# A change to a kernel

A Trainium2 kernel in raw Bass. Each change is traced through the code before it is run; then its result is given, and at the end why.

## The inputs

From the reference program:

~~~python
kernel_name = 'mk_xattn_ffn_d1_seqx_r4_665f51'
~~~

The reference program's inputs, by name, type and shape:

~~~text
x: float32 [16, 256, 256]
ctx_1024: float32 [16, 256, 256]
L0_xattn_Wq: float32 [256, 256]
L0_xattn_bq: float32 [256]
L0_xattn_Wk: float32 [256, 256]
L0_xattn_bk: float32 [256]
L0_xattn_Wv: float32 [256, 256]
L0_xattn_bv: float32 [256]
L0_ffn_Wg: float32 [256, 8]
L0_ffn_W1: float32 [8, 256, 1024]
L0_ffn_b1: float32 [8, 1024]
L0_ffn_W2: float32 [8, 1024, 256]
L0_ffn_b2: float32 [8, 256]
~~~

## The kernel

This version passes the check below. Parts that the changes do not touch are left out, as marked.

~~~python
import math
from contextlib import ExitStack
import numpy as np
import concourse.bass as bass
from concourse import mybir
F32 = mybir.dt.float32
F16 = mybir.dt.float16
BF16 = mybir.dt.bfloat16
I32 = mybir.dt.int32
ALU = mybir.AluOpType
ACT = mybir.ActivationFunctionType
AX = mybir.AxisListType
P = 128
def build(nc, x_d, ctx_d, wq_d, bq_d, wk_d, bk_d, wv_d, bv_d, wg_d, w1_d, b1_d, w2_d, b2_d, out_d):
    B, S, D = x_d.shape
    E, _, FF = w1_d.shape
    N = B * S
    K = max(N * 2 // E, 1)
    NT = N // P
    TP = 4
    NP = NT // TP
    PAIR = TP * P
    DC = D // P
    FC = FF // P
    KT = K // P
    SC = S // P
    EPS = 1e-5
    XS = 4.0
    AS = 16.0
    QS = XS * AS
    PS = 4096.0
    LIFT = PS * QS
    FS = 256.0
    SCORE = 1.0 / (XS * QS * math.sqrt(D))
    HI_ROUNDS, LO_ROUNDS = 8, 7
    LO_BITS = 2 * LO_ROUNDS
    STEP = [float(4 ** (HI_ROUNDS - 1 - r)) for r in range(HI_ROUNDS)] + [4.0 ** -(r + 1) for r in range(LO_ROUNDS)]
    ROUNDS = len(STEP)
    HOTS = 4
    KEEP = 5
    EARLY = 4
    ST_X1 = 4
    NOWHERE = float(N)
    LAST = B * S // P // 4 - 2
    with ExitStack() as stack:
        def sb(name, shape, dt=F32):
            return stack.enter_context(nc.sbuf_tensor(name, shape, dt))
        def sem(name):
            return stack.enter_context(nc.semaphore(name))
        rows_d = nc.dram_tensor("rows_d", [N, D + E], F32).ap()
# ... lines 51 to 54 left out
        onesf = sb("onesf", [P, P])
        pick = sb("pick", [P, E])
        order16 = sb("order16", [P, 4, P], BF16)
        iota16 = sb("iota16", [P, P, NT], BF16)
        iota8 = sb("iota8", [P, NT, KT])
        tileno = sb("tileno", [P, NT, KT])
        partno = sb("partno", [P, 1])
        mhalf = sb("mhalf", [P, TP])
        eps = sb("eps", [P, TP])
        act_tick = sb("act_tick", [P, 1]); dve_tick = sb("dve_tick", [P, 4]); pool_tick = sb("pool_tick", [P, KT + 1])
        w_hi = sb("w_hi", [P, DC, D], F16)
        w_lo = sb("w_lo", [P, DC, D], F16)
        wg = sb("wg", [P, DC, E])
        wgc = sb("wgc", [P, DC, E])
# ... lines 69 to 81 left out
        xn = sb("xn", [P, TP, D])
        xn2 = sb("xn2", [P, 2, TP, D])
        xrow = sb("xrow", [P, TP, 2, D], F16)
        st1 = sb("st1", [P, 2, 6]); st2 = sb("st2", [P, 2, 6]); st2L = sb("st2L", [P, 2, 2, 6])
        rstd1 = sb("rstd1", [P, TP]); nmr1 = sb("nmr1", [P, TP])
        rstd2 = sb("rstd2", [P, TP]); rstd2L = sb("rstd2L", [P, 2, TP]); nmr2L = sb("nmr2L", [P, 2, TP])
        xT = [sb(f"xT{i}", [P, DC, PAIR], F16) for i in "hl"]
        cT = [sb(f"cT{i}", [P, DC, PAIR], F16) for i in "hl"]
        gT = [sb(f"gT{i}", [P, DC, PAIR], F16) for i in "hl"]
# ... lines 91 to 95 left out
        logit = sb("logit", [P, NT, E])
        gate = sb("gate", [P, NT, E])
        HT = NT // 2
# ... lines 99 to 116 left out
        place = sb("place", [P, 2, NT, E])
        pos = sb("pos", [P, NT, E], I32)
        loi = sb("loi", [P, NT, E], I32); hii = sb("hii", [P, NT, E], I32)
        lo_e = sb("lo_e", [P, NT], BF16)
        hi_e = sb("hi_e", [P, NT])
        oneh = sb("oneh", [P, P, NT], BF16)
        inhi = sb("inhi", [P, NT, KT])
        val = sb("val", [P, NT, 2, KT], BF16)
        idp = sb("idp", [P, 2, KT])
# ... lines 126 to 149 left out
        bank = [stack.enter_context(nc.psum_tensor(f"bank{i}", [P, 2, 512], F32)) for i in range(4)]
        A_, B_, C_, D_ = bank
        rowT16 = [a.bitcast(F16)[:, 0:4 * P] for a in (C_[:, 0, :], C_[:, 1, :], D_[:, 1, :], C_[:, 0, :])]
        names = """ld_x0 ld_x1 ld_wqk ld_wv ld_wg ld_b ld_bv ld_b2 ld_c0 ld_c1 const0 const1 const2 const3 and_s same_s
            w_hi_s w_lo_s b_tr b_col wqk_tr wq_sum_s bq_s wq_off_s wqc_s wqc_hi wqc_lo wk_hi wk_lo
            m_mm m_hi m_lo u_mm ub_s wgc_s
            ln1_st ln1_var ln1_rstd ln1_mr ln1_nmr xn_rdy xbv wg_hi_s wg_lo_s
            x_tr x_hi x_lo c_tr c_hi c_lo g_mm g_hi g_lo v_mm v_hi v_lo
            s_mm s_max s_nb s_exp s_ri p_tr p_hi p_lo o_mm o_ev
            ln2_st ln2_var ln2_rstd late_st late_var late_rstd ln2_nmr xn2_pool xn2_rdy row_hi row_lo row_t st_x1 st_xn
            x2_tr x2_ev l_mm l_ev
            gate_r st_gate key_tr key_ev srch_c kint_s khi_s klo_s krel_s thr_s thr3_s srch_cmp srch_act srch_mm t12i_s tshl_s kth_s half_s
            kq_s kq_mm above_s tot_s pref_mm pos_a pos_s split_i early_s
# ... lines 163 to 167 left out
        def phase_a(body):
            for n in range(NP + 2):
                body(n, n)
        def runs(n, k, shift):
            return 0 <= k - shift < NP
        LD_X, LD_C = (s["ld_x0"], s["ld_x1"]), (s["ld_c0"], s["ld_c1"])
        def landed(n):
            return 16 * (n // 2 + 1)
        def half(a, h):
            return a[:, :, h * 2 * P:(h + 1) * 2 * P]
        def by_half(b, h):
            return b[:, h, :].rearrange("p (c k) -> p c k", c=2)
        def tiles(n):
            return bass.ds(n * TP, TP)
# ... lines 182 to 195 left out
            def body(n, k):
                if n + 2 < NP:
                    sp.wait_ge(s["c_tr"], n + 1)
                    sp.dma_start(ctx[:, n % 2], cv[:, tiles(n + 2), :]).then_inc(LD_C[n % 2], 16)
                    sp.wait_ge(s["ln1_st"], 2 * (n + 1))
                    sp.dma_start(xres[:, tiles(n + 2), :], xv[:, tiles(n + 2), :]).then_inc(LD_X[n % 2], 16)
                if k == 3:
                    sp.dma_start(w1r[:, :, :], w1_d[0].rearrange("(c p) f -> p c f", p=P)).then_inc(s["ld_w1"], 16)
                if k == NP - 2:
                    sp.dma_start(w2r[:, :, :], w2_d[0].rearrange("(c p) f -> p c f", p=P)).then_inc(s["ld_w2"], 16)
                if runs(n, k, 2):
                    sp.wait_ge(s["row_lo"], TP * (n - 1))
                    if n - 2 < LAST:
                        if n >= 3:
                            sp.wait_ge(s["l_mm"], n - 2)
                        for t in range(TP):
                            sp.dma_start_transpose(x2T[:, :, t * P:(t + 1) * P], xrow[:, t].rearrange("p a d -> p (a d)")).then_inc(s["row_t"], 16)
                    sp.dma_start(rv[:, tiles(n - 2), 0:D], xrow[:].rearrange("p t a d -> p t (a d)").bitcast(F32)).then_inc(s["st_xn"], 16)
# ... lines 214 to 230 left out
            def next_w1(e):
                sp.wait_ge(s["w1_lo_s"], 4 * e)
                sp.dma_start(w1r[:, :, :], w1_d[e].rearrange("(c p) f -> p c f", p=P)).then_inc(s["ld_w1"], 16)
# ... lines 234 to 246 left out
        def _(pool):
# ... lines 248 to 263 left out
            pool.iota(tileno[:], [[1, NT], [0, KT]], base=0, channel_multiplier=0,
                      allow_small_or_imprecise_dtypes=True).then_inc(s["const2"], 1)
            pool.iota(partno[:], [[0, 1]], base=0, channel_multiplier=1,
                      allow_small_or_imprecise_dtypes=True).then_inc(s["const2"], 1)
            pool.memset(lift[:], math.log(LIFT)).then_inc(s["const2"], 1)
            def pairs_of(a, h=None):
                v4 = a[:].rearrange("p (a b) -> p a b", a=2)
                return v4 if h is None else v4[:, h:h + 1]
            def ln1_scale(n):
                pool.wait_ge(s["ln1_st"], 2 * (n + 1))
                if n:
                    pool.wait_ge(s["xn_rdy"], TP * n)
                pool.tensor_scalar(pairs_of(rstd1), st1[:, :, 2:6:3], 1.0 / D, EPS, ALU.mult, ALU.add).then_inc(s["ln1_var"], 1)
                pool.wait_ge(s["ln1_var"], n + 1)
                pool.tensor_tensor(rstd1[:], rstd1[:], mhalf[:], ALU.pow).then_inc(s["ln1_rstd"], 1)
                pool.wait_ge(s["ln1_rstd"], n + 1)
                pool.tensor_tensor(pairs_of(nmr1), st1[:, :, 1:6:3], pairs_of(rstd1), ALU.mult).then_inc(s["ln1_mr"], 1)
                pool.wait_ge(s["ln1_mr"], n + 1)
                pool.tensor_scalar(nmr1[:], nmr1[:], -1.0, 1.0, ALU.mult, ALU.add).then_inc(s["ln1_nmr"], 1)
            def late_rstd(m):
                i = m - LAST
                pool.wait_ge(s["late_st"], 2 * (i + 1))
                pool.tensor_scalar(pairs_of(rstd2L[:, i]), st2L[:, i, :, 2:6:3], 1.0 / (D * XS * XS), EPS / (XS * XS), ALU.mult, ALU.add).then_inc(s["late_var"], 1)
                pool.wait_ge(s["late_var"], i + 1)
                pool.tensor_tensor(rstd2L[:, i], rstd2L[:, i], mhalf[:], ALU.pow).then_inc(s["late_rstd"], 1)
            def add_bv(n):
                pool.wait_ge(s["xn_rdy"], TP * (n + 1))
                pool.tensor_tensor(xres[:, tiles(n), :], xres[:, tiles(n), :], bv_bc[:].unsqueeze(1).broadcast_to([P, TP, D]), ALU.add).then_inc(s["xbv"], 1)
            def split_rows(m, meanwhile=None):
                if m >= 1:
                    pool.wait_ge(s["st_xn"], 16 * m)
                    pool.wait_ge(s["row_t"], 16 * TP * min(m, LAST))
                if m < LAST:
                    pool.tensor_copy(xrow[:, :, 0, :], xn2[:, m % 2]).then_inc(s["row_hi"], TP)
                else:
                    for t in range(TP):
                        pool.tensor_copy(xrow[:, t, 0, :], xn2[:, m % 2, t]).then_inc(s["row_hi"], 1)
                if meanwhile:
                    meanwhile(m + 1)
                pool.wait_ge(s["row_hi"], TP * (m + 1))
                if m < LAST:
                    pool.tensor_tensor(xrow[:, :, 1, :], xn2[:, m % 2], xrow[:, :, 0, :], ALU.subtract).then_inc(s["row_lo"], TP)
                else:
                    for t in range(TP):
                        pool.tensor_tensor(xrow[:, t, 1, :], xn2[:, m % 2, t], xrow[:, t, 0, :], ALU.subtract).then_inc(s["row_lo"], 1)
            def normed_rows(m):
                pool.wait_ge(s["ln2_st"], 2 * (m + 1))
                pool.tensor_scalar(pairs_of(rstd2), st2[:, :, 2:6:3], 1.0 / (D * XS * XS), EPS / (XS * XS), ALU.mult, ALU.add).then_inc(s["ln2_var"], 1)
                pool.wait_ge(s["ln2_var"], m + 1)
                pool.tensor_tensor(rstd2[:], rstd2[:], mhalf[:], ALU.pow).then_inc(s["ln2_rstd"], 1)
                pool.wait_ge(s["ln2_rstd"], m + 1)
                for t in range(TP):
                    pool.tensor_scalar(xn2[:, m % 2, t], xres[:, m * TP + t], st2[:, t // 2, 1 + 3 * (t % 2):2 + 3 * (t % 2)], rstd2[:, t:t + 1],
                                       ALU.subtract, ALU.mult).then_inc(s["xn2_pool"], 1)
                pool.wait_ge(s["xn2_pool"], TP * (m + 1))
                split_rows(m)
            pool.wait_ge(s["const1"], 5)
            ln1_scale(0)
            pool.iota(iota16[:], [[1, P], [0, NT]], base=0, channel_multiplier=0,
                      allow_small_or_imprecise_dtypes=True).then_inc(s["const3"], 1)
            ln1_scale(1)
            pool.wait_ge(s["ld_bv"], 16)
            add_bv(0)
            pool.tensor_copy(ident16[:], ident[:]).then_inc(s["ident16_s"], 1)
# ... lines 328 to 332 left out
            pool.memset(gain[:, 0:HI_ROUNDS + 2:HI_ROUNDS + 1, 3:4], 0.0)
            pool.memset(c128[:], 128.0).then_inc(s["srch_c"], 1)
            def body(n, k):
                if runs(n, k, -1) and k != 0:
                    ln1_scale(n + 1)
                if runs(n, k, 2) and n - 2 < LAST:
                    normed_rows(n - 2)
                if runs(n, k, -1):
                    add_bv(n + 1)
                if n == NP:
                    late_rstd(LAST)
                    pool.wait_ge(s["xn2_rdy"], TP)
                    split_rows(LAST, late_rstd)
                if n == NP + 1:
                    pool.wait_ge(s["xn2_rdy"], 2 * TP)
                    split_rows(LAST + 1)
# ... lines 349 to 387 left out
        def _(act):
            def hi(dst, src, mm, done, count, scale=1.0, bias=0.0, func=ACT.Identity):
                act.wait_ge(s[mm], count)
                act.activation(dst, src, func, bias=bias, scale=scale).then_inc(s[done], 1)
# ... lines 392 to 404 left out
            def x1_evict(m):
                for h in range(2):
                    act.wait_ge(s["x2_tr"], 2 * (m - LAST) + h + 1)
                    act.activation(half(x1T[m - LAST], h), by_half(C_, h), ACT.Copy).then_inc(s["x2_ev"], 1)
            def evict_v(n):
                if n < NP - 1:
                    act.wait_ge(s["v_mm"], n + 1)
                    act.activation(v[0][:, n % 2], D_[:].rearrange("p a (b d) -> p (a b) d", d=D), ACT.Identity).then_inc(s["v_hi"], 1)
                else:
                    for h in range(2):
                        act.wait_ge(s["v_mm"], n + 1 + h)
                        act.activation(v[0][:, n % 2, 2 * h:2 * h + 2], D_[:, h, :].rearrange("p (b d) -> p b d", d=D), ACT.Identity).then_inc(s["v_hi"], 1)
            def w1_hi(e, c):
                act.activation(w1[0][:, c], w1r[:, c], ACT.Copy, scale=FS).then_inc(s["w1_hi_s"], 1)
# ... lines 419 to 431 left out
            evict_v(0)
            def body(n, k):
                if runs(n, k, 0):
                    hi(xT[0][:], C_[:], "x_tr", "x_hi", n + 1, scale=XS)
                    if k == 0:
                        act.wait_ge(s["ub_s"], 1)
                    for c in range(DC):
                        act.wait_ge(s["g_mm"], DC * n + c + 1)
                        act.activation(gT[0][:, c, :], A_[:, c, :], ACT.Identity, bias=ub[:, c:c + 1]).then_inc(s["g_hi"], 1)
                if k == 0:
                    act.wait_ge(s["ld_wg"], 16)
                    act.activation(wg16[:, :, 0:E], wg[:], ACT.Copy, scale=AS).then_inc(s["wg_hi_s"], 1)
                    act.wait_ge(s["const2"], 5)
                if n == NP - 1:
                    evict_v(n)
                if runs(n, k, 1):
                    for h in range(2):
                        hi(half(pT[0], h), by_half(B_, h), "p_tr", "p_hi", 2 * (n - 1) + h + 1, scale=PS / LIFT)
                if runs(n, k, -1):
                    apply_ln1(n + 1)
                if runs(n, k, 0) and 0 < n < NP - 1:
                    evict_v(n)
                if runs(n, k, -1):
                    hi(cT[0][:], B_[:], "c_tr", "c_hi", n + 2, scale=XS)
                if n in (NP - 3, NP - 2):
                    act.wait_ge(s["ld_w1"], 16)
                    w1_hi(0, n - (NP - 3))
                if k >= NP:
                    x1_evict(n - 2)
                    if n == NP:
                        act.activation(act_tick[:], eps[:, 0:1], ACT.Sigmoid)
                    apply_ln2(n - 2)
                if runs(n, k, 0):
                    if k != 0:
                        act.wait_ge(s["p_tr"], 2 * n)
                        act.wait_ge(s["s_ri"], n)
                    for h in range(2):
                        act.wait_ge(s["s_max"], 2 * n + h + 1)
                        act.activation(nbias[:, 2 * h:2 * h + 2], nmax[:, 2 * h:2 * h + 2], ACT.Identity, bias=lift[:], scale=SCORE).then_inc(s["s_nb"], 1)
                        act.wait_ge(s["s_nb"], 2 * n + h + 1)
                        for t in range(2 * h, 2 * h + 2):
                            act.activation(prob[:, t, :], D_[:, t // 2, (t % 2) * S:(t % 2 + 1) * S], ACT.Exp,
                                           bias=nbias[:, t:t + 1], scale=SCORE,
                                           accum_out=rsum[:, t:t + 1]).then_inc(s["s_exp"], 1)
# ... lines 476 to 538 left out
        def _(dve):
            def stats(n, st, a, h):
                dve.bn_stats(st[:, h, :], xres[:, n * TP + 2 * h:n * TP + 2 * h + 2, :].rearrange("p t d -> p d t")).then_inc(s[a + "_st"], 1)
            def lo(dst, src, hi_, ready, count, done, scale=None):
                dve.wait_ge(s[ready], count)
                if scale is None:
                    dve.tensor_tensor(dst, src, hi_, ALU.subtract).then_inc(s[done], 1)
                else:
                    dve.scalar_tensor_tensor(dst, src, scale, hi_, ALU.mult, ALU.subtract).then_inc(s[done], 1)
# ... lines 548 to 559 left out
                dve.tensor_tensor(order16[:, 0], same16[:], before16[:], ALU.mult).then_inc(s["early_s"], 1)
                dve.tensor_copy(order16[:, 1:4], same16[:, :].unsqueeze(1).broadcast_to([P, 3, P])).then_inc(s["early_s"], 1)
# ... lines 562 to 580 left out
            lo(cT[1][:], C_[:], cT[0][:], "c_hi", 1, "c_lo", XS)
            lo(m_w[1][:].rearrange("p c d -> p (c d)"), A_[:, 0, :], m_w[0][:].rearrange("p c d -> p (c d)"), "m_hi", 1, "m_lo", 1.0 / AS)
            def small_results():
                dve.wait_ge(s["u_mm"], 2)
                dve.tensor_scalar(ub[:], A_[:, 1, P:P + DC], XS, None, ALU.mult).then_inc(s["ub_s"], 1)
                dve.scalar_tensor_tensor(wgc[:], A_[:, 1, 2 * P:2 * P + E].unsqueeze(1).broadcast_to([P, DC, E]), -1.0 / D, wg[:],
                                         ALU.mult, ALU.add).then_inc(s["wgc_s"], 1)
                dve.wait_ge(s["ub_s"], 1)
            def body(n, k):
                def next_stats():
                    dve.wait_ge(s["ln1_nmr"], n + 1)
                    dve.wait_ge(LD_X[(n + 1) % 2], landed(n + 1))
                    for h in range(2):
                        stats(n + 1, st1, "ln1", h)
                def low_v():
                    if n < NP - 1:
                        lo(v[1][:, n % 2], D_[:].rearrange("p a (b d) -> p (a b) d", d=D), v[0][:, n % 2], "v_hi", n + 1, "v_lo")
                    else:
                        for h in range(2):
                            lo(v[1][:, n % 2, 2 * h:2 * h + 2], D_[:, h, :].rearrange("p (b d) -> p b d", d=D),
                               v[0][:, n % 2, 2 * h:2 * h + 2], "v_hi", n + 1 + h, "v_lo")
                def x1_stats(h):
                    m = n - 1
                    if m < LAST:
                        if h == 0 and n >= 2:
                            dve.wait_ge(s["xn2_pool"], TP * (n - 1))
                        st, name = st2, "ln2_st"
                    else:
                        st, name = st2L[:, m - LAST], "late_st"
                    dve.wait_ge(s["o_ev"], TP * m + 2 * h + 2)
                    dve.bn_stats(st[:, h, :], xres[:, m * TP + 2 * h:m * TP + 2 * h + 2, :].rearrange("p t d -> p d t")).then_inc(s[name], 1)
# ... lines 612 to 616 left out
                    dve.scalar_tensor_tensor(n2, st2L[:, i, :, 1:6:3], -1.0, r2, ALU.mult, ALU.mult).then_inc(s["ln2_nmr"], 1)
# ... lines 618 to 623 left out
                def add_attended(t):
                    if t % 2 == 0:
                        dve.wait_ge(s["o_mm"], TP * (n - 1) + t + 2)
                    xt = xres[:, (n - 1) * TP + t]
                    dve.scalar_tensor_tensor(xt, A_[:, t // 2, (t % 2) * D:(t % 2 + 1) * D], rinv[:, t:t + 1], xt,
                                             ALU.mult, ALU.add).then_inc(s["o_ev"], 1)
                def row_max():
                    for h in range(2):
                        dve.wait_ge(s["s_mm"], 2 * n + h + 1)
                        if n:
                            dve.wait_ge(s["s_nb"], 2 * n)
                        dve.tensor_reduce(nmax[:, 2 * h:2 * h + 2], D_[:, h, :].rearrange("p (b k) -> p b k", k=S), AX.X, ALU.max, negate=True).then_inc(s["s_max"], 1)
# ... lines 636 to 638 left out
                    small_results()
                    low_v()
                if runs(n, k, 0):
                    lo(xT[1][:], C_[:], xT[0][:], "x_hi", n + 1, "x_lo", XS)
                    for c in range(DC):
                        dve.wait_ge(s["g_hi"], DC * n + c + 1)
                        dve.scalar_tensor_tensor(gT[1][:, c, :], A_[:, c, :], ub[:, c:c + 1], gT[0][:, c, :],
                                                 ALU.add, ALU.subtract).then_inc(s["g_lo"], 1)
                if n == NP - 1:
                    low_v()
# ... lines 649 to 653 left out
                    dve.wait_ge(s["s_ri"], n)
                if runs(n, k, 0) and 0 < n < NP - 1:
                    low_v()
                if 0 <= n - 3 < LAST:
                    src = D_ if n == NP else C_
                    dve.wait_ge(s["l_mm"], n - 2)
                    dve.tensor_reduce(logit[:, tiles(n - 3), :], src[:, 0, 0:2 * TP * E].rearrange("p (t a e) -> p t e a", a=2, e=E),
                                      AX.X, ALU.add).then_inc(s["l_ev"], 1)
                if n == NP - 1:
                    row_max()
                if n == NP:
                    late_scale(LAST)
                if runs(n, k, 1):
                    dve.wait_ge(s["xbv"], n)
                    for t in range(TP):
                        add_attended(t)
                if runs(n, k, -1):
                    lo(cT[1][:], B_[:], cT[0][:], "c_hi", n + 2, "c_lo", XS)
                if runs(n, k, 0) and n < NP - 1:
                    row_max()
                if runs(n, k, 1):
                    for h in range(2):
                        x1_stats(h)
                if k == 0:
# ... lines 678 to 755 left out
            def places(e, first):
                if not first:
                    dve.wait_ge(s["id_mm"], e)
                dve.tensor_copy(lo_e[:], loi[:, :, bass.ds(e, 1)].rearrange("p t o -> p (t o)")).then_inc(s["lo_s"], 1)
                dve.tensor_copy(hi_e[:], hii[:, :, bass.ds(e, 1)].rearrange("p t o -> p (t o)")).then_inc(s["hie_s"], 1)
                dve.wait_ge(s["hie_s"], e + 1)
                dve.tensor_tensor(inhi[:], iota8[:], hi_e[:, :].unsqueeze(2).broadcast_to([P, NT, KT]), ALU.is_equal).then_inc(s["hi_s"], 1)
                dve.wait_ge(s["hi_s"], e + 1)
                dve.tensor_tensor(val[:, :, 0, :], inhi[:], tileno[:], ALU.mult).then_inc(s["val_s"], 1)
                dve.tensor_scalar(val[:, :, 1, :], inhi[:], partno[:, 0:1], None, ALU.mult).then_inc(s["val_s"], 1)
                dve.wait_ge(s["lo_s"], e + 1)
            def onehot(j):
                part = slice(NT // HOTS * j, NT // HOTS * (j + 1))
                dve.tensor_tensor(oneh[:, :, part], iota16[:, :, part], lo_e[:, part].unsqueeze(1).broadcast_to([P, P, NT // HOTS]),
                                  ALU.is_equal).then_inc(s["hot_s"], 1)
            def read_list(e, first, from_=D_):
                dve.wait_ge(s["id_mm"], e + 1)
                if not first:
                    dve.wait_ge(s["ids_s_"], e)
                dve.tensor_copy(idp[:], from_[:, 0, 0:2 * KT].rearrange("p (a t) -> p a t", a=2)).then_inc(s["id_ev"], 1)
# ... lines 776 to 793 left out
            def b1_of(e, first):
                if not first:
                    dve.wait_ge(s["h_hi"], 2 * FC * e)
                dve.tensor_copy(b1e[:], bcol[:, bass.ds(e * FC, FC)]).then_inc(s["b1e_s"], 1)
# ... lines 798 to 861 left out
        def _(pe):
# ... lines 863 to 872 left out
            def x_transposes(n):
                for h in range(2):
                    pe.wait_ge(s["xn_rdy"], TP * n + 2 * h + 2)
                    last = transposes(C_, xn, 2 * h, 2 * h + 2)
                last.then_inc(s["x_tr"], 1)
            def half_T(out, src, h):
                for t in range(2):
                    for c in range(2):
                        last = pe.transpose(out[:, h, (2 * c + t) * P:(2 * c + t + 1) * P],
                                            src[:, 2 * h + t, c * P:(c + 1) * P], ident[:])
                return last
            def keep_awake(out, moving, times):
                for _ in range(times):
                    pe.matmul(out, before16[:], moving, start=True, stop=True)
# ... lines 887 to 896 left out
            NR = NB1 + 2 * DC
# ... lines 898 to 908 left out
            def small_products():
                pe.wait_ge(s["b_col"], 1)
                for d in range(DC):
                    for e in range(DC):
                        last = pe.matmul(A_[:, 1, P + d:P + d + 1], wqc[:, e, d * P:(d + 1) * P], bcol[:, NB1 + DC + e:NB1 + DC + e + 1],
                                         start=e == 0, stop=e == DC - 1)
                last.then_inc(s["u_mm"], 1)
                pe.wait_ge(s["ld_wg"], 16)
                pe.wait_ge(s["const1"], 6)
                for d in range(DC):
                    last = pe.matmul(A_[:, 1, 2 * P:2 * P + E], onesf[:], wg[:, d, :], start=d == 0, stop=d == DC - 1)
                last.then_inc(s["u_mm"], 1)
            def project_g(n):
                pe.wait_ge(s["c_lo"], n + 1)
                if n == 0:
                    pe.wait_ge(s["m_lo"], 1)
                    pe.wait_ge(s["ub_s"], 1)
                    pe.wait_ge(s["wgc_s"], 1)
                if n >= 2:
                    pe.wait_ge(s["o_ev"], TP * (n - 1))
                for e in range(DC):
                    pairs(A_[:, e, :], lambda a, d: m_w[a][:, d, e * P:(e + 1) * P],
                          lambda b, d: cT[b][:, d, :], DC).then_inc(s["g_mm"], 1)
            def transpose_p(n):
                for h in range(2):
                    pe.wait_ge(s["s_exp"], TP * (n - 1) + 2 * h + 2)
                    half_T(B_, prob, h).then_inc(s["p_tr"], 1)
# ... lines 936 to 944 left out
            def router(m):
                pe.wait_ge(s["row_t"], 16 * TP * (m + 1))
                pe.wait_ge(s["wg_lo_s"], 1)
                to = C_
                if m + 3 < NP:
                    pe.wait_ge(s["x_lo"], m + 4)
                else:
                    pe.wait_ge(s["s_exp"], TP * NP)
                    to = D_
                for t in range(TP):
                    for c in range(2 * DC):
                        last = pe.matmul(to[:, 0, t * 2 * E:(t + 1) * 2 * E], x2T[:, c, t * P:(t + 1) * P], wg16[:, c % DC, :],
                                         start=c == 0, stop=c == 2 * DC - 1)
                last.then_inc(s["l_mm"], 1)
            def attend(n):
                pe.wait_ge(s["v_lo"], n if n < NP else n + 1)
                if n < NP:
                    pe.wait_ge(s["g_lo"], DC * (n + 1))
                for t in range(TP):
                    if t % 2 == 0:
                        pe.wait_ge(s["p_lo"], 2 * (n - 1) + t // 2 + 1)
                    pairs(A_[:, t // 2, (t % 2) * D:(t % 2 + 1) * D], lambda a, c: pT[a][:, c, t * P:(t + 1) * P],
                          lambda b, c: v[b][:, (n - 1) % 2, (t // SC) * SC + c, :], SC).then_inc(s["o_mm"], 1)
            def transpose_ctx(n):
                pe.wait_ge(LD_C[(n + 1) % 2], landed(n + 1))
                if n:
                    pe.wait_ge(s["p_lo"], 2 * n)
                transposes(B_, ctx[:, (n + 1) % 2], 0, TP).then_inc(s["c_tr"], 1)
            def score(n):
                pe.wait_ge(s["g_lo"], DC * (n + 1))
                pe.wait_ge(s["x_lo"], n + 1)
                for t in range(TP):
                    if t == 0 or n == NP - 1 and t == 2:
                        pe.wait_ge(s["v_lo"], n + 1 + t // 2)
                    b0 = (t // SC) * S
                    last = pairs(D_[:, t // 2, (t % 2) * S:(t % 2 + 1) * S], lambda a, e: xT[a][:, e, t * P:(t + 1) * P],
                                 lambda b, e: gT[b][:, e, b0:b0 + S], DC)
                    if t % 2 == 1:
                        last.then_inc(s["s_mm"], 1)
            def transpose_x(n):
                if n >= 3:
                    pe.wait_ge(s["l_ev"], n - 2)
                x_transposes(n + 1)
            def x1_transposes(m):
                pe.wait_ge(s["l_ev"] if m == LAST else s["x2_ev"], LAST - 1 if m == LAST else 2)
                for h in range(2):
                    pe.wait_ge(s["o_ev"], TP * m + 2 * h + 2)
                    half_T(C_, xres[:, m * TP:(m + 1) * TP], h).then_inc(s["x2_tr"], 1)
            def late_router(m, h):
                to = (D_[:, 1], B_[:, 0])[m - LAST]
                if m > LAST:
                    pe.wait_ge(s["p_lo"], 2 * NP)
                elif h == 0:
                    pe.wait_ge(s["s_exp"], TP * NP)
                pe.wait_ge(s["x2_ev"], 2 * (m - LAST) + h + 1)
                for t in range(2 * h, 2 * h + 2):
                    for d in range(DC):
                        last = pe.matmul(to[:, t * E:(t + 1) * E], x1T[m - LAST][:, d, t * P:(t + 1) * P], wgc[:, d, :],
                                         start=d == 0, stop=d == DC - 1)
                if h:
                    last.then_inc(s["l_mm"], 1)
            def body(n, k):
                if k == 0:
                    project_v(0)
                    small_products()
                    x_transposes(0)
                if runs(n, k, 0):
                    project_g(n)
                if runs(n, k, 1):
                    transpose_p(n)
                if runs(n, k, 0) and k != 0:
                    project_v(n)
                if n == NP:
                    x1_transposes(LAST)
                    late_router(LAST, 0)
                if 0 <= n - 3 < LAST:
                    router(n - 3)
                if n == NP - 1:
                    score(n)
                if runs(n, k, 1):
                    attend(n)
                if runs(n, k, -1):
                    transpose_ctx(n)
                if runs(n, k, 0) and n < NP - 1:
                    score(n)
                if runs(n, k, -1):
                    transpose_x(n)
                if n == NP:
                    x1_transposes(LAST + 1)
                    late_router(LAST + 1, 0)
                    late_router(LAST + 1, 1)
                    late_router(LAST, 1)
# ... lines 1037 to 1042 left out
            pe.wait_ge(s["half_s"], 1)
            pe.wait_ge(s["srch_c"], 1)
            pe.matmul(A_[:, 1, 3:4], same16[:], c128[:], start=True, stop=True, skip_group_check=True)
            for r in range(ROUNDS):
                if r:
                    pe.wait_ge(s["thr_s"], r)
                pe.matmul(A_[:, 1, 2:3], same16[:], c128[:], start=True, stop=False, skip_group_check=True)
                pe.wait_ge(s["srch_act"], r + 1)
                pe.matmul(A_[:, 1, 2:3], half16[:], cnt[:, 2:3], start=False, stop=False, skip_group_check=True)
                pe.wait_ge(s["srch_cmp"], 2 * (r + 1))
                pe.matmul(A_[:, 1, 0:2], same16[:], cnt[:, 0:2], start=False, stop=True, skip_group_check=True).then_inc(s["srch_mm"], 1)
            pe.wait_ge(s["kq_s"], 1)
            pe.wait_ge(s["key_ev"], 2)
            pe.matmul(A_[:, 0, 0:E], onesf[:], kth_q[:], start=True, stop=True).then_inc(s["kq_mm"], 1)
            pe.wait_ge(s["tot_s"], 4)
            pe.wait_ge(s["early_s"], 2)
            order = order16[:].rearrange("q a p -> q (a p)")
            for j in range(4):
                pe.matmul(B_[:, 0, j * P:], tot[:, j // 2, j % 2:j % 2 + 1].broadcast_to([P, P]), order[:, 0:(4 - j) * P],
                          start=j == 0, stop=False)
            pe.wait_ge(s["above_s"], 2)
            pe.matmul(B_[:, 0, :], before16[:], above[:].rearrange("p a t e -> p (a t e)"), start=False, stop=True).then_inc(s["pref_mm"], 1)
            def list_part(e, j):
                if j == 0:
                    pe.wait_ge(s["val_s"], 2 * (e + 1))
                pe.wait_ge(s["hot_s"], HOTS * e + j + 1)
                for t in range(NT // HOTS * j, NT // HOTS * (j + 1)):
                    last = pe.matmul(D_[:, 0, 0:2 * KT], oneh[:, :, t], val[:, t].rearrange("p a j -> p (a j)"),
                                     start=t == 0, stop=t == NT - 1)
                if j == HOTS - 1:
                    last.then_inc(s["id_mm"], 1)
            def list_of(e, first):
                if not first:
                    pe.wait_ge(s["id_ev"], e)
                for j in range(HOTS):
                    list_part(e, j)
            def row_transposes(t):
                pe.wait_ge(s[f"gat_{t}"], 16)
                if t == 3:
                    pe.wait_ge(s["ex0_act"], 1)
                for c in range(4):
                    last = pe.transpose(rowT16[t][:, c * P:(c + 1) * P], ex16[:, t, c * P:(c + 1) * P], ident16[:])
                last.then_inc(s["ex_tr"], 1)
            def early_unit(f, q):
                cols = slice(q * 256, (q + 1) * 256)
                return pairs(bank[f // 2][:, f % 2, cols], lambda a, c: w1[a][:, c, f * P:(f + 1) * P],
                             lambda b, c: exT[:, DC * b + c, cols], DC)
# ... lines 1090 to 1110 left out
                if next2:
                    list_of(e + 2, False)
            list_of(0, True)
            keep_awake(C_[:, 1, 0:2 * P], iota16[:].rearrange("p a t -> p (a t)")[:, 0:2 * P], 16)
            pe.wait_ge(s["id_ev"], 1)
            pe.wait_ge(s["ident16_s"], 1)
            list_part(1, 0)
            list_part(1, 1)
            row_transposes(0)
            list_part(1, 2)
            row_transposes(1)
            list_part(1, 3)
            pe.wait_ge(s["w1_lo_s"], 4)
            pe.wait_ge(s["ex0_act"], 1)
# ... lines 1125 to 1138 left out
INS = ["x", "ctx_1024", "L0_xattn_Wq", "L0_xattn_bq", "L0_xattn_Wk", "L0_xattn_bk", "L0_xattn_Wv", "L0_xattn_bv",
       "L0_ffn_Wg", "L0_ffn_W1", "L0_ffn_b1", "L0_ffn_W2", "L0_ffn_b2"]
def kernel(**inputs):
# ... lines 1142 to 1145 left out
    for name in INS:
        a = np.ascontiguousarray(inputs[name])
        arrays[f"in_{name}"] = a
        args.append(nc.dram_tensor(f"in_{name}", a.shape, mybir.dt.from_np(a.dtype), kind="ExternalInput").ap())
    out = nc.dram_tensor("out", inputs["x"].shape, F32, kind="ExternalOutput").ap()
# ... lines 1151 to 1154 left out
~~~

## The check

Each version is built for the chip and then run in the instruction-level simulator with its race detector on. The run must end, and the outputs must be finite and agree with the reference within bounds. A version can fail by a data race, a semaphore race, a deadlock, NaN or inf, wrong values, a read of memory that it has not written, or a refusal by the build. The simulator fills memory that was never written with NaN and refuses most reads of bytes that still belong to an earlier tile.

## Change 1, to the kernel above

~~~diff
--- before.py
+++ after.py
@@ -55,11 +55,11 @@
         onesf = sb("onesf", [P, P])
         pick = sb("pick", [P, E])
         order16 = sb("order16", [P, 4, P], BF16)
-        iota16 = sb("iota16", [P, P, NT], BF16)
+        iota16 = sb("iota16", [P, P], BF16)
         iota8 = sb("iota8", [P, NT, KT])
         tileno = sb("tileno", [P, NT, KT])
         partno = sb("partno", [P, 1])
-        mhalf = sb("mhalf", [P, TP])
+        mhalf = sb("mhalf", [P, 2, TP])
         eps = sb("eps", [P, TP])
         act_tick = sb("act_tick", [P, 1]); dve_tick = sb("dve_tick", [P, 4]); pool_tick = sb("pool_tick", [P, KT + 1])
         w_hi = sb("w_hi", [P, DC, D], F16)
@@ -82,9 +82,9 @@
         xn = sb("xn", [P, TP, D])
         xn2 = sb("xn2", [P, 2, TP, D])
         xrow = sb("xrow", [P, TP, 2, D], F16)
-        st1 = sb("st1", [P, 2, 6]); st2 = sb("st2", [P, 2, 6]); st2L = sb("st2L", [P, 2, 2, 6])
-        rstd1 = sb("rstd1", [P, TP]); nmr1 = sb("nmr1", [P, TP])
-        rstd2 = sb("rstd2", [P, TP]); rstd2L = sb("rstd2L", [P, 2, TP]); nmr2L = sb("nmr2L", [P, 2, TP])
+        st12 = sb("st12", [P, 2, 2, 6]); st1, st2 = st12[:, 0], st12[:, 1]; st2L = sb("st2L", [P, 2, 2, 6])
+        rstd12 = sb("rstd12", [P, 2, TP]); rstd1, rstd2 = rstd12[:, 0], rstd12[:, 1]; nmr1 = sb("nmr1", [P, TP])
+        rstd2L = sb("rstd2L", [P, 2, TP]); nmr2L = sb("nmr2L", [P, 2, TP])
         xT = [sb(f"xT{i}", [P, DC, PAIR], F16) for i in "hl"]
         cT = [sb(f"cT{i}", [P, DC, PAIR], F16) for i in "hl"]
         gT = [sb(f"gT{i}", [P, DC, PAIR], F16) for i in "hl"]
@@ -117,9 +117,9 @@
         place = sb("place", [P, 2, NT, E])
         pos = sb("pos", [P, NT, E], I32)
         loi = sb("loi", [P, NT, E], I32); hii = sb("hii", [P, NT, E], I32)
-        lo_e = sb("lo_e", [P, NT], BF16)
+        lo_e = sb("lo_e", [P, NT, 2], BF16)
         hi_e = sb("hi_e", [P, NT])
-        oneh = sb("oneh", [P, P, NT], BF16)
+        oneh = sb("oneh", [P, NT, P], BF16)
         inhi = sb("inhi", [P, NT, KT])
         val = sb("val", [P, NT, 2, KT], BF16)
         idp = sb("idp", [P, 2, KT])
@@ -153,10 +153,10 @@
         names = """ld_x0 ld_x1 ld_wqk ld_wv ld_wg ld_b ld_bv ld_b2 ld_c0 ld_c1 const0 const1 const2 const3 and_s same_s
             w_hi_s w_lo_s b_tr b_col wqk_tr wq_sum_s bq_s wq_off_s wqc_s wqc_hi wqc_lo wk_hi wk_lo
             m_mm m_hi m_lo u_mm ub_s wgc_s
-            ln1_st ln1_var ln1_rstd ln1_mr ln1_nmr xn_rdy xbv wg_hi_s wg_lo_s
+            ln1_st var_s rstd_s ln1_mr ln1_nmr xn_rdy xbv wg_hi_s wg_lo_s
             x_tr x_hi x_lo c_tr c_hi c_lo g_mm g_hi g_lo v_mm v_hi v_lo
             s_mm s_max s_nb s_exp s_ri p_tr p_hi p_lo o_mm o_ev
-            ln2_st ln2_var ln2_rstd late_st late_var late_rstd ln2_nmr xn2_pool xn2_rdy row_hi row_lo row_t st_x1 st_xn
+            ln2_st late_st late_var late_rstd ln2_nmr xn2_pool xn2_rdy row_hi row_lo row_t st_x1 st_xn
             x2_tr x2_ev l_mm l_ev
             gate_r st_gate key_tr key_ev srch_c kint_s khi_s klo_s krel_s thr_s thr3_s srch_cmp srch_act srch_mm t12i_s tshl_s kth_s half_s
             kq_s kq_mm above_s tot_s pref_mm pos_a pos_s split_i early_s
@@ -269,23 +269,30 @@
             def pairs_of(a, h=None):
                 v4 = a[:].rearrange("p (a b) -> p a b", a=2)
                 return v4 if h is None else v4[:, h:h + 1]
-            def ln1_scale(n):
-                pool.wait_ge(s["ln1_st"], 2 * (n + 1))
-                if n:
-                    pool.wait_ge(s["xn_rdy"], TP * n)
-                pool.tensor_scalar(pairs_of(rstd1), st1[:, :, 2:6:3], 1.0 / D, EPS, ALU.mult, ALU.add).then_inc(s["ln1_var"], 1)
-                pool.wait_ge(s["ln1_var"], n + 1)
-                pool.tensor_tensor(rstd1[:], rstd1[:], mhalf[:], ALU.pow).then_inc(s["ln1_rstd"], 1)
-                pool.wait_ge(s["ln1_rstd"], n + 1)
-                pool.tensor_tensor(pairs_of(nmr1), st1[:, :, 1:6:3], pairs_of(rstd1), ALU.mult).then_inc(s["ln1_mr"], 1)
-                pool.wait_ge(s["ln1_mr"], n + 1)
-                pool.tensor_scalar(nmr1[:], nmr1[:], -1.0, 1.0, ALU.mult, ALU.add).then_inc(s["ln1_nmr"], 1)
+            def scales(i, first, second):
+                if first:
+                    pool.wait_ge(s["ln1_st"], 2 * (i + 1))
+                    if i:
+                        pool.wait_ge(s["xn_rdy"], TP * i)
+                if second:
+                    pool.wait_ge(s["ln2_st"], 2 * (i - 2))
+                which = slice(0 if first else 1, 2 if second else 1)
+                pool.tensor_scalar(rstd12[:, which].rearrange("p w (a b) -> p (w a) b", a=2),
+                                   st12[:, which].rearrange("p w a k -> p (w a) k")[:, :, 2:6:3],
+                                   1.0 / (D * XS * XS), EPS / (XS * XS), ALU.mult, ALU.add).then_inc(s["var_s"], 1)
+                pool.wait_ge(s["var_s"], i + 1)
+                pool.tensor_tensor(rstd12[:, which], rstd12[:, which], mhalf[:, which], ALU.pow).then_inc(s["rstd_s"], 1)
+                pool.wait_ge(s["rstd_s"], i + 1)
+                if first:
+                    pool.tensor_tensor(pairs_of(nmr1), st1[:, :, 1:6:3], rstd1.rearrange("p (a b) -> p a b", a=2), ALU.mult).then_inc(s["ln1_mr"], 1)
+                    pool.wait_ge(s["ln1_mr"], i + 1)
+                    pool.tensor_scalar(nmr1[:], nmr1[:], -1.0, XS, ALU.mult, ALU.add).then_inc(s["ln1_nmr"], 1)
             def late_rstd(m):
                 i = m - LAST
                 pool.wait_ge(s["late_st"], 2 * (i + 1))
                 pool.tensor_scalar(pairs_of(rstd2L[:, i]), st2L[:, i, :, 2:6:3], 1.0 / (D * XS * XS), EPS / (XS * XS), ALU.mult, ALU.add).then_inc(s["late_var"], 1)
                 pool.wait_ge(s["late_var"], i + 1)
-                pool.tensor_tensor(rstd2L[:, i], rstd2L[:, i], mhalf[:], ALU.pow).then_inc(s["late_rstd"], 1)
+                pool.tensor_tensor(rstd2L[:, i], rstd2L[:, i], mhalf[:, 0], ALU.pow).then_inc(s["late_rstd"], 1)
             def add_bv(n):
                 pool.wait_ge(s["xn_rdy"], TP * (n + 1))
                 pool.tensor_tensor(xres[:, tiles(n), :], xres[:, tiles(n), :], bv_bc[:].unsqueeze(1).broadcast_to([P, TP, D]), ALU.add).then_inc(s["xbv"], 1)
@@ -307,21 +314,16 @@
                     for t in range(TP):
                         pool.tensor_tensor(xrow[:, t, 1, :], xn2[:, m % 2, t], xrow[:, t, 0, :], ALU.subtract).then_inc(s["row_lo"], 1)
             def normed_rows(m):
-                pool.wait_ge(s["ln2_st"], 2 * (m + 1))
-                pool.tensor_scalar(pairs_of(rstd2), st2[:, :, 2:6:3], 1.0 / (D * XS * XS), EPS / (XS * XS), ALU.mult, ALU.add).then_inc(s["ln2_var"], 1)
-                pool.wait_ge(s["ln2_var"], m + 1)
-                pool.tensor_tensor(rstd2[:], rstd2[:], mhalf[:], ALU.pow).then_inc(s["ln2_rstd"], 1)
-                pool.wait_ge(s["ln2_rstd"], m + 1)
                 for t in range(TP):
                     pool.tensor_scalar(xn2[:, m % 2, t], xres[:, m * TP + t], st2[:, t // 2, 1 + 3 * (t % 2):2 + 3 * (t % 2)], rstd2[:, t:t + 1],
                                        ALU.subtract, ALU.mult).then_inc(s["xn2_pool"], 1)
                 pool.wait_ge(s["xn2_pool"], TP * (m + 1))
                 split_rows(m)
             pool.wait_ge(s["const1"], 5)
-            ln1_scale(0)
-            pool.iota(iota16[:], [[1, P], [0, NT]], base=0, channel_multiplier=0,
+            scales(0, True, False)
+            pool.iota(iota16[:], [[1, P]], base=0, channel_multiplier=0,
                       allow_small_or_imprecise_dtypes=True).then_inc(s["const3"], 1)
-            ln1_scale(1)
+            scales(1, True, False)
             pool.wait_ge(s["ld_bv"], 16)
             add_bv(0)
             pool.tensor_copy(ident16[:], ident[:]).then_inc(s["ident16_s"], 1)
@@ -333,8 +335,8 @@
             pool.memset(gain[:, 0:HI_ROUNDS + 2:HI_ROUNDS + 1, 3:4], 0.0)
             pool.memset(c128[:], 128.0).then_inc(s["srch_c"], 1)
             def body(n, k):
-                if runs(n, k, -1) and k != 0:
-                    ln1_scale(n + 1)
+                if 1 <= n < NP:
+                    scales(n + 1, n + 1 < NP, n >= 2)
                 if runs(n, k, 2) and n - 2 < LAST:
                     normed_rows(n - 2)
                 if runs(n, k, -1):
@@ -432,7 +434,7 @@
             evict_v(0)
             def body(n, k):
                 if runs(n, k, 0):
-                    hi(xT[0][:], C_[:], "x_tr", "x_hi", n + 1, scale=XS)
+                    hi(xT[0][:], C_[:], "x_tr", "x_hi", n + 1)
                     if k == 0:
                         act.wait_ge(s["ub_s"], 1)
                     for c in range(DC):
@@ -581,10 +583,8 @@
             lo(cT[1][:], C_[:], cT[0][:], "c_hi", 1, "c_lo", XS)
             lo(m_w[1][:].rearrange("p c d -> p (c d)"), A_[:, 0, :], m_w[0][:].rearrange("p c d -> p (c d)"), "m_hi", 1, "m_lo", 1.0 / AS)
             def small_results():
-                dve.wait_ge(s["u_mm"], 2)
+                dve.wait_ge(s["u_mm"], 1)
                 dve.tensor_scalar(ub[:], A_[:, 1, P:P + DC], XS, None, ALU.mult).then_inc(s["ub_s"], 1)
-                dve.scalar_tensor_tensor(wgc[:], A_[:, 1, 2 * P:2 * P + E].unsqueeze(1).broadcast_to([P, DC, E]), -1.0 / D, wg[:],
-                                         ALU.mult, ALU.add).then_inc(s["wgc_s"], 1)
                 dve.wait_ge(s["ub_s"], 1)
             def body(n, k):
                 def next_stats():
@@ -639,7 +639,7 @@
                     small_results()
                     low_v()
                 if runs(n, k, 0):
-                    lo(xT[1][:], C_[:], xT[0][:], "x_hi", n + 1, "x_lo", XS)
+                    lo(xT[1][:], C_[:], xT[0][:], "x_hi", n + 1, "x_lo")
                     for c in range(DC):
                         dve.wait_ge(s["g_hi"], DC * n + c + 1)
                         dve.scalar_tensor_tensor(gT[1][:, c, :], A_[:, c, :], ub[:, c:c + 1], gT[0][:, c, :],
@@ -654,11 +654,6 @@
                     dve.wait_ge(s["s_ri"], n)
                 if runs(n, k, 0) and 0 < n < NP - 1:
                     low_v()
-                if 0 <= n - 3 < LAST:
-                    src = D_ if n == NP else C_
-                    dve.wait_ge(s["l_mm"], n - 2)
-                    dve.tensor_reduce(logit[:, tiles(n - 3), :], src[:, 0, 0:2 * TP * E].rearrange("p (t a e) -> p t e a", a=2, e=E),
-                                      AX.X, ALU.add).then_inc(s["l_ev"], 1)
                 if n == NP - 1:
                     row_max()
                 if n == NP:
@@ -669,9 +664,21 @@
                         add_attended(t)
                 if runs(n, k, -1):
                     lo(cT[1][:], B_[:], cT[0][:], "c_hi", n + 2, "c_lo", XS)
+                if n == NP:
+                    for h in range(2):
+                        x1_stats(h)
+                if 0 <= n - 3 < LAST:
+                    src = D_ if n == NP else C_
+                    dve.wait_ge(s["l_mm"], n - 2)
+                    dve.tensor_reduce(logit[:, tiles(n - 3), :], src[:, 0, 0:2 * TP * E].rearrange("p (t a e) -> p t e a", a=2, e=E),
+                                      AX.X, ALU.add).then_inc(s["l_ev"], 1)
+                if n == NP - 1:
+                    dve.wait_ge(s["u_mm"], 2)
+                    dve.scalar_tensor_tensor(wgc[:], C_[:, 1, 0:E].unsqueeze(1).broadcast_to([P, DC, E]), -1.0 / D, wg[:],
+                                             ALU.mult, ALU.add).then_inc(s["wgc_s"], 1)
                 if runs(n, k, 0) and n < NP - 1:
                     row_max()
-                if runs(n, k, 1):
+                if runs(n, k, 1) and n < NP:
                     for h in range(2):
                         x1_stats(h)
                 if k == 0:
@@ -756,7 +763,7 @@
             def places(e, first):
                 if not first:
                     dve.wait_ge(s["id_mm"], e)
-                dve.tensor_copy(lo_e[:], loi[:, :, bass.ds(e, 1)].rearrange("p t o -> p (t o)")).then_inc(s["lo_s"], 1)
+                dve.tensor_copy(lo_e[:], loi[:, :, bass.ds(e, 1)].broadcast_to([P, NT, 2])).then_inc(s["lo_s"], 1)
                 dve.tensor_copy(hi_e[:], hii[:, :, bass.ds(e, 1)].rearrange("p t o -> p (t o)")).then_inc(s["hie_s"], 1)
                 dve.wait_ge(s["hie_s"], e + 1)
                 dve.tensor_tensor(inhi[:], iota8[:], hi_e[:, :].unsqueeze(2).broadcast_to([P, NT, KT]), ALU.is_equal).then_inc(s["hi_s"], 1)
@@ -766,7 +773,9 @@
                 dve.wait_ge(s["lo_s"], e + 1)
             def onehot(j):
                 part = slice(NT // HOTS * j, NT // HOTS * (j + 1))
-                dve.tensor_tensor(oneh[:, :, part], iota16[:, :, part], lo_e[:, part].unsqueeze(1).broadcast_to([P, P, NT // HOTS]),
+                dve.tensor_tensor(oneh[:, part].rearrange("p t (k o) -> p t k o", o=2),
+                                  iota16[:].rearrange("p (k o) -> p k o", o=2).unsqueeze(1).broadcast_to([P, NT // HOTS, P // 2, 2]),
+                                  lo_e[:, part].unsqueeze(2).broadcast_to([P, NT // HOTS, P // 2, 2]),
                                   ALU.is_equal).then_inc(s["hot_s"], 1)
             def read_list(e, first, from_=D_):
                 dve.wait_ge(s["id_mm"], e + 1)
@@ -913,17 +922,11 @@
                         last = pe.matmul(A_[:, 1, P + d:P + d + 1], wqc[:, e, d * P:(d + 1) * P], bcol[:, NB1 + DC + e:NB1 + DC + e + 1],
                                          start=e == 0, stop=e == DC - 1)
                 last.then_inc(s["u_mm"], 1)
-                pe.wait_ge(s["ld_wg"], 16)
-                pe.wait_ge(s["const1"], 6)
-                for d in range(DC):
-                    last = pe.matmul(A_[:, 1, 2 * P:2 * P + E], onesf[:], wg[:, d, :], start=d == 0, stop=d == DC - 1)
-                last.then_inc(s["u_mm"], 1)
             def project_g(n):
                 pe.wait_ge(s["c_lo"], n + 1)
                 if n == 0:
                     pe.wait_ge(s["m_lo"], 1)
                     pe.wait_ge(s["ub_s"], 1)
-                    pe.wait_ge(s["wgc_s"], 1)
                 if n >= 2:
                     pe.wait_ge(s["o_ev"], TP * (n - 1))
                 for e in range(DC):
@@ -990,12 +993,19 @@
                 for h in range(2):
                     pe.wait_ge(s["o_ev"], TP * m + 2 * h + 2)
                     half_T(C_, xres[:, m * TP:(m + 1) * TP], h).then_inc(s["x2_tr"], 1)
+            def router_sums():
+                pe.wait_ge(s["ld_wg"], 16)
+                pe.wait_ge(s["const1"], 6)
+                for d in range(DC):
+                    last = pe.matmul(C_[:, 1, 0:E], onesf[:], wg[:, d, :], start=d == 0, stop=d == DC - 1)
+                last.then_inc(s["u_mm"], 1)
             def late_router(m, h):
                 to = (D_[:, 1], B_[:, 0])[m - LAST]
                 if m > LAST:
                     pe.wait_ge(s["p_lo"], 2 * NP)
                 elif h == 0:
                     pe.wait_ge(s["s_exp"], TP * NP)
+                    pe.wait_ge(s["wgc_s"], 1)
                 pe.wait_ge(s["x2_ev"], 2 * (m - LAST) + h + 1)
                 for t in range(2 * h, 2 * h + 2):
                     for d in range(DC):
@@ -1017,14 +1027,16 @@
                 if n == NP:
                     x1_transposes(LAST)
                     late_router(LAST, 0)
-                if 0 <= n - 3 < LAST:
-                    router(n - 3)
                 if n == NP - 1:
                     score(n)
                 if runs(n, k, 1):
                     attend(n)
                 if runs(n, k, -1):
                     transpose_ctx(n)
+                if 0 <= n - 3 < LAST:
+                    router(n - 3)
+                if n == NP - 1:
+                    router_sums()
                 if runs(n, k, 0) and n < NP - 1:
                     score(n)
                 if runs(n, k, -1):
@@ -1043,6 +1055,8 @@
             pe.wait_ge(s["half_s"], 1)
             pe.wait_ge(s["srch_c"], 1)
             pe.matmul(A_[:, 1, 3:4], same16[:], c128[:], start=True, stop=True, skip_group_check=True)
+            pe.wait_ge(s["early_s"], 2)
+            order = order16[:].rearrange("q a p -> q (a p)")
             for r in range(ROUNDS):
                 if r:
                     pe.wait_ge(s["thr_s"], r)
@@ -1051,12 +1065,12 @@
                 pe.matmul(A_[:, 1, 2:3], half16[:], cnt[:, 2:3], start=False, stop=False, skip_group_check=True)
                 pe.wait_ge(s["srch_cmp"], 2 * (r + 1))
                 pe.matmul(A_[:, 1, 0:2], same16[:], cnt[:, 0:2], start=False, stop=True, skip_group_check=True).then_inc(s["srch_mm"], 1)
+                if r >= ROUNDS - 5:
+                    keep_awake(D_[:, 0, 0:2 * P], order[:, 0:2 * P], 4)
             pe.wait_ge(s["kq_s"], 1)
             pe.wait_ge(s["key_ev"], 2)
             pe.matmul(A_[:, 0, 0:E], onesf[:], kth_q[:], start=True, stop=True).then_inc(s["kq_mm"], 1)
             pe.wait_ge(s["tot_s"], 4)
-            pe.wait_ge(s["early_s"], 2)
-            order = order16[:].rearrange("q a p -> q (a p)")
             for j in range(4):
                 pe.matmul(B_[:, 0, j * P:], tot[:, j // 2, j % 2:j % 2 + 1].broadcast_to([P, P]), order[:, 0:(4 - j) * P],
                           start=j == 0, stop=False)
@@ -1067,7 +1081,7 @@
                     pe.wait_ge(s["val_s"], 2 * (e + 1))
                 pe.wait_ge(s["hot_s"], HOTS * e + j + 1)
                 for t in range(NT // HOTS * j, NT // HOTS * (j + 1)):
-                    last = pe.matmul(D_[:, 0, 0:2 * KT], oneh[:, :, t], val[:, t].rearrange("p a j -> p (a j)"),
+                    last = pe.matmul(D_[:, 0, 0:2 * KT], oneh[:, t], val[:, t].rearrange("p a j -> p (a j)"),
                                      start=t == 0, stop=t == NT - 1)
                 if j == HOTS - 1:
                     last.then_inc(s["id_mm"], 1)
@@ -1111,14 +1125,14 @@
                 if next2:
                     list_of(e + 2, False)
             list_of(0, True)
-            keep_awake(C_[:, 1, 0:2 * P], iota16[:].rearrange("p a t -> p (a t)")[:, 0:2 * P], 16)
+            keep_awake(C_[:, 1, 0:2 * P], oneh[:, 0:2].rearrange("p a k -> p (a k)"), 40)
             pe.wait_ge(s["id_ev"], 1)
             pe.wait_ge(s["ident16_s"], 1)
             list_part(1, 0)
             list_part(1, 1)
             row_transposes(0)
+            row_transposes(1)
             list_part(1, 2)
-            row_transposes(1)
             list_part(1, 3)
             pe.wait_ge(s["w1_lo_s"], 4)
             pe.wait_ge(s["ex0_act"], 1)
~~~

### Trace

1. Hunks, in order.
- Buffers: `iota16` becomes [P, P], `mhalf` [P, 2, TP], `lo_e` [P, NT, 2], `oneh` [P, NT, P].
- `st12` and `rstd12` hold the layer-1 and layer-2 statistics. `var_s` and `rstd_s` replace four semaphores.
- Pool: `scales(i, first, second)` replaces `ln1_scale` and the head of `normed_rows`. nmr1 now ends in XS. `late_rstd` uses `mhalf[:, 0]`.
- ACT and DVE: the XS scale leaves x_hi and x_lo.
- DVE: the wgc build moves from `small_results` to n == NP-1 and reads `C_[:, 1, 0:E]`. The logit reduce moves after cT lo. `x1_stats` at n == NP moves before it.
- DVE: `places` and `onehot` use the new layouts.
- PE: the wg column sums become `router_sums` into `C_[:, 1]`. `router` moves after `transpose_ctx`. The wgc_s wait moves to `late_router`.
- PE: `early_s` is awaited earlier, and search rounds get `keep_awake` into `D_[:, 0]`. The later `keep_awake` reads `oneh[:, 0:2]` 40 times. One `row_transposes` moves.

2. `scales` counts. Setup gives i = 0 and 1, leaving var_s = 2. Body n = 1 gives i = 2, first only, and waits var_s 3. Body n = 2 gives i = 3 with both, and waits ln2_st 2*(3-2) = 2, which is m = 0 complete. Body n = NP-1 gives i = NP, second only, and waits ln2_st 2*(NP-2). That is m = NP-3 = LAST-1, the last `st2` group. `normed_rows(n - 2)` then runs for n = 2..NP-1, each after its own `scales`. All counts match.

3. Does `st2` get overwritten too early? `x1_stats` for m = n-1 waits `xn2_pool` >= TP*(n-1), i.e. `normed_rows(n-2)` complete, whose reads of st2 and rstd2 follow the rstd_s wait. `rstd1` is protected by `xn_rdy` TP*i. Closed.

4. Does the combined `scales` deadlock? In body n it needs ln2_st of m = n-2, issued by DVE in body n-1. It feeds ln1_nmr for `apply_ln1(n+1)` in body n. No printed wait of DVE body n-1 needs that. The call place of `next_stats` is left out. No cycle shows in the printed lines.

5. Scaling. With EPS/(XS*XS) and 1/(D*XS*XS), rstd1 is XS times larger. nmr1 = XS - mean*rstd1 scales the former value by XS, and x_hi/x_lo lose exactly XS. `apply_ln1` is left out, but an affine use of both scales xn uniformly. No disagreement shows.

6. `router_sums` bank. At n = NP-1, `transpose_x` does not run, and `router(NP-4)` just before waits x_lo >= NP, so both readers of the last x transposes are past: x_lo follows x_hi. Writing `C_[:, 1, 0:E]` is therefore ordered. The logit partial sums lie in `C_[:, 0]`, another bank. Closed.

7. Who orders the next PE write to bank `C_[:, 1]` after the DVE read for wgc? DVE order in body NP-1: `row_max()`, add_attended for m = NP-2 (o_ev reaches TP*(NP-1)), logit reduce for m = NP-4 (l_ev reaches NP-3), `dve.wait_ge(s["u_mm"], 2)`, then the wgc read of `C_[:, 1, 0:E]` with wgc_s.
PE order after `router_sums` in body NP-1: nothing from `score`, `transpose_x` or `attend`. In body NP: `transpose_p(NP)` waits s_exp up to TP*(NP-1)+4 = TP*NP. That needs s_max of `row_max` at NP-1, earlier on DVE than the wgc read. Next comes `x1_transposes(LAST)`: l_ev >= LAST-1 = NP-3, then o_ev >= TP*(NP-2)+4 = TP*(NP-1) for h = 1, then `half_T(C_, ..., 1)`, writing `C_[:, 1, ...]`.
All three thresholds are reached by DVE instructions before the wgc read. `pe.wait_ge(s["wgc_s"], 1)` stands in `late_router(LAST, 0)`, after `x1_transposes(LAST)`. So the h = 1 transposes and the DVE read of the same bank and columns are unordered. The Trainium skill's page on PSUM says a TensorE write and a VectorE read on one bank and quadrant must be guarded by semaphore. In the old code the sums lay in `A_[:, 1]`, and `project_g(0)` waited for wgc_s. This is a race.

8. The remaining wgc question: is it written before its PE read? `late_router(LAST, 0)` waits wgc_s 1, and later reads follow on PE. Closed.

9. Moved router and deadlock. DVE body n reaches the reduce after o_mm, c_hi n+2 and (at NP-1) its row_max. PE issues attend, transpose_ctx, then router, so each precedes its consumer. At n = NP, `router(NP-3)` writes `D_[:, 0]` after s_exp TP*NP, and `late_router(LAST, 0)` uses `D_[:, 1]`. `x1_stats` at NP needs only o_ev of m = NP-1, made by DVE just before. No cycle.

10. Search `keep_awake`. It reads `before16` and `order16`, the latter after `early_s` 2. It writes `D_[:, 0, 0:256]`. The last printed reader there is the logit reduce of m = NP-3, before the search in DVE order, and the search rounds wait on DVE compares. Its writes are start=True and nothing accumulates across them. Nothing found.

11. `onehot` shapes. Output [P, NT/4, 64, 2], iota16 broadcast over tiles, `lo_e[:, part]` [P, NT/4, 2] unsqueezed to [P, NT/4, 64, 2]. All agree, and the matmul takes `oneh[:, t]` as [P, P]. `val` is unchanged.

12. `keep_awake` on `oneh[:, 0:2]`. PE issues `list_of(0, True)`, whose last matmul raises id_mm to 1, then 40 matmuls reading `oneh` tiles 0 and 1 with no increment. Then it waits id_ev, ident16_s, and in `list_part(1, 0)` val_s 4 and hot_s 5.
DVE's `places(1, False)` waits only id_mm >= 1, then `onehot(0)` for e = 1 writes tiles 0..NT/4-1. The DVE call sequence is left out. Yet no PE increment lies between the 40 matmuls and the wait for hot_s 5, which this very `onehot(0)` must supply. So no wait on PE's progress past those matmuls could precede the write without deadlock. Before the change the moving operand was the constant `iota16`; now it is a rewritten buffer. This read and write are unordered on every schedule: a second race.

13. Weighing. The two faults are of the same kind: the wgc read in bank `C_[:, 1]` against the transposes at n = NP, met first, and the `oneh` read against its rewriting for expert 1. Both lack any ordering semaphore, whatever the timing. Counts, shapes and scaling otherwise hold. The forecast is a data race.

Verdict before the run: it fails with a data race (chance of passing: 4 in 100).

### Result

The version failed with a data race.

~~~text
PsumBankConflict: PSUM bank conflict (core 0): PE WRITE(bank2) and the earlier DVE READ(bank2) both use PSUM bank 5, partitions 0-31, and nothing orders them: the earlier instruction is DVE instruction #156 and engine PE is only synchronized with DVE instructions through #155.
Prior Instruction I-1876 : DVE TensorScalarPtr wait:S[u_mm]>=2 out=[dt.float32@wgc_set:[[16, 128], [1, 16]]] in=[dt.float32@bank2_set+512:[[1024, 128], [0, 2], [1, 8]], -0.00390625, dt.float32@wg_set:[[16, 128], [1, 16]]] op0=AluOpType.mult reverse0=False op1=AluOpType.add reverse1=False apply_transpose=False is_tensor_scalar_addr=False is_scalar_tensor_tensor=True is_tensor_tensor_scan=False negate_second_output=False  update:S[wgc_s]++1
Current Instruction I-3711 :  PE Matmult wait:S[o_ev]>=28 out=[dt.float32@bank2_set+512:[[1024, 128], [1, 128]]] in=[dt.float32@ident_set:[[128, 128], [1, 128]], dt.float32@xres_set+6656:[[8192, 128], [1, 128]]] start_tensor_calc=True stop_tensor_calc=True is_transpose=True tile_size=(128, 128) tile_position=(0, 0) 
~~~

## Trying a fix

Step 7 found it: DVE instruction #156, I-1876, reads `C_[:, 1, 0:E]` (bank2+512, PSUM bank 5); I-3711, waiting o_ev>=28, is the h = 1 transpose. `wgc_s` must precede that write. Step 12's `oneh` race needs a constant operand too: `order`, already awaited through `early_s`.

~~~diff
--- before.py
+++ after.py
@@ -993,4 +993,6 @@
                 for h in range(2):
                     pe.wait_ge(s["o_ev"], TP * m + 2 * h + 2)
+                    if h:
+                        pe.wait_ge(s["wgc_s"], 1)
                     half_T(C_, xres[:, m * TP:(m + 1) * TP], h).then_inc(s["x2_tr"], 1)
             def router_sums():
@@ -1126,5 +1128,5 @@
                     list_of(e + 2, False)
             list_of(0, True)
-            keep_awake(C_[:, 1, 0:2 * P], oneh[:, 0:2].rearrange("p a k -> p (a k)"), 40)
+            keep_awake(C_[:, 1, 0:2 * P], order[:, 0:2 * P], 40)
             pe.wait_ge(s["id_ev"], 1)
             pe.wait_ge(s["ident16_s"], 1)
~~~

The `wgc_s` wait puts the DVE read before the h = 1 transposes. DVE needs only `u_mm` 2 and earlier PE work for it, so no cycle arises. `order` has the 256 columns needed, and no printed line rewrites it after `early_s`, so `oneh` is free for expert 1. The main remaining risk is a hidden conflict in left-out search or eviction lines, such as a reader of `D_[:, 0]` during the new search matmuls. Chance of passing: 86 in 100.

The patched version passed the check.

The run confirms that the patched kernel passes in the simulator; it was not run on a chip. The `wgc_s` wait cures the race, and the h = 0 transposes may still overlap the wgc read. The `oneh` hunk was not tested alone. The forecast's "needs only `u_mm` 2 and earlier PE work" is false: earlier on DVE, `row_max` waits for ACT's `s_nb` and the n = 7 body for Pool's `xbv`. The change's own `wgc_s` wait in `late_router` is now redundant.

## Why change 1 failed

The rule, from the message and the skill's PSUM page, is that PE and DVE accesses to one bank and quadrant need a semaphore. Before the change the sums lay in `A_[:, 1]`, and `project_g(0)` waited for `wgc_s`. A chip can be harmed: by that page an overlap raises `PSUM_COLLISION` and colliding reads mostly get wrong data, and transposes that land first destroy the sums. No chip run is shown.

The trace in hindsight. The forecast before the run was right. Step 7 decided it, with the exact pair.

Three details are false. Step 7 says "All three thresholds are reached by DVE instructions"; `s_exp` is incremented by ACT's Exp, after DVE's `s_max`. Step 9 puts the reduce after "c_hi n+2"; at n = 7 and 8 `runs(n, k, -1)` is false, so that wait is absent. Step 12 says that `places(1, False)` "waits only id_mm >= 1"; it also waits for DVE's own `hie_s`, `hi_s` and `lo_s`, and `id_mm` is its only wait on PE. None of the three affects the findings.

No run shows step 12's `oneh` race, as the check stopped earlier. The code supports it: no PE increment follows the 40 matmuls before the wait for `hot_s` 5. The patched version lacks it, since those matmuls read `order`.

Steps 4, 5, 10 and 12 touch left-out lines; the pass of the patched version supports steps 4, 5 and 10 in the simulator.

To carry over. When a PSUM temporary moves to another bank, find that bank's next writer on PE and check that its waits cover the DVE read itself, not only DVE instructions issued before it. When a filler matmul's operand changes, check who next rewrites that buffer.
